# A change to a kernel

A Trainium2 kernel in raw Bass for eight cores. Each change is traced through the code before it is run; then its result is given, and at the end why.

## The inputs

From the reference program:

~~~python
kernel_name = 'mk_hybrid_d1_jaxref_1024_357f7b'
~~~

The reference program's inputs, by name, type and shape, before any split over the cores:

~~~text
L0_attn_a_out: float32 [8, 2048, 1024]
L0_attn_a_W_write: float32 [1024, 1024]
L0_attn_a_W_read: float32 [1024, 1024]
L0_attn_a_W_beta: float32 [8, 1024]
L0_attn_a_decay: float32 [8]
L0_attn_b_Wqkv: float32 [1024, 3072]
L0_attn_b_Wo: float32 [1024, 1024]
L0_ffn_w_gate: float32 [2816, 1024]
L0_ffn_w_up: float32 [2816, 1024]
L0_ffn_w_down: float32 [1024, 2816]
~~~

## The kernel

This version passes the check below. Parts that the changes do not touch are left out, as marked.

~~~python
import numpy as np
import ml_dtypes
import concourse.bass as bass
import concourse.mybir as mybir
from concourse.bass_utils import run_bass_kernel_spmd
from contextlib import ExitStack
F32 = mybir.dt.float32
BF16 = mybir.dt.bfloat16
U16 = mybir.dt.uint16
U32 = mybir.dt.uint32
AF = mybir.ActivationFunctionType
ALU = mybir.AluOpType
AX = mybir.AxisListType
T = 2048
D = 1024
NT = 16
H = 8
DHB = 64
II = 2816
NI = 22
LN_EPS = 1e-5
M23 = 8388608.0
M22 = 4194304.0
QC0 = M22 * 4.0 / 3.0
QSC = float(np.sqrt(M22 / 6.0))
BFNP = np.dtype(ml_dtypes.bfloat16)
def host_constants():
# ... lines 28 to 31 left out
    c["eye8"] = np.tile(np.eye(128, dtype=np.float32), (1, 8)).astype(BFNP)
# ... lines 33 to 43 left out
    for nm, tab in (("ropec", np.cos(freqs)), ("ropes", np.sin(freqs))):
        c[nm] = np.ascontiguousarray(
            tab.reshape(NT, 128, HD2).transpose(1, 0, 2).reshape(128, NT * HD2)).astype(BFNP)
    return c
CONST_SPECS = [
    ("eye128", [128, 128], BF16), ("eye8", [128, 1024], BF16),
# ... lines 50 to 54 left out
SEMS = [
# ... lines 56 to 63 left out
    "a_xnTpe", "a_bpe", "a_kTpe", "a_kbTpe", "a_vpe", "a_upe", "a_utpe", "a_atpe", "a_zpe", "a_ype",
    "a_kcdpe", "a_vnpe", "a_ope", "a_spe", "a_oTpe", "a_pj",
    "a_rstd", "a_xn", "a_xnT", "a_sq", "a_be", "a_rn", "a_kT", "a_kbT", "a_z", "a_yu", "a_kcd", "a_vn", "a_o",
    "a_s", "a_oT", "a_ut", "a_ssq",
    "a_mv", "a_nb", "a_n2", "a_cols", "a_beta", "a_kn", "a_kb", "a_kd", "a_kde", "a_vb", "a_um", "a_y0", "a_at",
    "a_res",
    "q_in0", "q_in1", "q_in2", "q_t", "q_sq", "q_done", "q_tr0", "q_tr1", "q_out0", "q_out1",
# ... lines 71 to 79 left out
    def __init__(self, eng, sem):
        self.eng, self.sem, self.n = eng, sem, 0
    def mark(self, instr):
        instr.then_inc(self.sem, 1)
        self.n += 1
    def sync(self):
        self.eng.wait_ge(self.sem, self.n)
class Mem:
    def __init__(self, nc, ctx):
        self.x_in = nc.dram_tensor("x", [T, D], F32, kind="ExternalInput").ap()
        self.w = {}
        for name, shape in (("Ww", [D, D]), ("Wr", [D, D]), ("Wb", [H, D]), ("decay_t", [128, H]),
                            ("Wqkv", [D, 3 * D]), ("Wo", [D, D]), ("wg", [II, D]), ("wu", [II, D]),
                            ("wd", [D, II])):
            self.w[name] = nc.dram_tensor(name, shape, F32, kind="ExternalInput").ap()
        self.consts_d = {}
        for name, shape, dt_ in CONST_SPECS:
            self.consts_d[name] = nc.dram_tensor(name, shape, dt_, kind="ExternalInput").ap()
        self.y_out = nc.dram_tensor("y", [T, D], F32, kind="ExternalOutput").ap()
        self.scr = {}
        for name, shape, dt_ in (("wgT", [128, 8, II], BF16), ("wuT", [128, 8, II], BF16),
                                 ("wdT", [128, NI, D], BF16), ("qkv16", [D, 3 * D], BF16),
                                 ("wo16", [D, D], BF16), ("aob", [T, D], BF16), ("xr", [T, D], F32)):
            self.scr[name] = nc.dram_tensor(name + "_scr", shape, dt_, kind="Internal").ap()
        def sbuf(st, name, shape, dt_):
            return st.enter_context(nc.sbuf_tensor(name, shape, dt_))
# ... lines 106 to 108 left out
        with ExitStack() as st:
            def units(name, n=1):
                return [sbuf(st, name + str(k), [128, 1024], BF16) for k in range(n)]
            self.JUNK = sbuf(st, "junk", [128, 1024], BF16)
            tables = self.JUNK[:].bitcast(F32)
# ... lines 114 to 130 left out
            self.QT = [sbuf(st, "qtrans%d" % k, [128, 2048], BF16) for k in range(2)]
            self.XNA = units("a_xn", 4)
            self.XNTA, self.KN, self.KB, self.KT, self.KBT = (units(n)[0] for n in ("a_xnT", "a_kn", "a_kb", "a_kT", "a_kbT"))
            self.KC, self.KD, self.VB, self.KDE, self.AT = (units(n, 3) for n in ("a_kc", "a_kd", "a_vb", "a_kde", "a_at"))
            self.UM, self.UTM, self.RZ, self.KCD, self.VN, self.OA, self.OT = (
                units(n)[0] for n in ("a_um", "a_utm", "a_rz", "a_kcd", "a_vn", "a_o", "a_oT"))
# ... lines 137 to 165 left out
        self.PS = ctx.enter_context(nc.psum_tensor("PS", [128, 4096], F32))
        self.S = {name: ctx.enter_context(nc.semaphore(name)) for name in SEMS}
    def bankf(self, i, ncols=512):
        return self.PS[:, 512 * i:512 * i + ncols]
    def bankb(self, i, ncols=1024):
        return self.PS[:].bitcast(BF16)[:, 1024 * i:1024 * i + ncols]
    def pairf(self, i):
        return self.PS[:, 512 * i:512 * i + 1024]
    def headf(self, i, h):
        return self.PS[:, 512 * i + h * 128:512 * i + h * 128 + 128]
    def xs(self, n, half):
        return self.X[:, n * D + half * 512:n * D + half * 512 + 512]
    def hc(self, a, n=1):
        return self.HC[:, a:a + n]
    def col(self, n, a, w=8):
        return self.COLS[:, (n % 4) * 96 + a:(n % 4) * 96 + a + w]
    def qtasks(self):
        tasks = []
        for src, dst in (("wg", "wgT"), ("wu", "wuT")):
            s4 = self.w[src].rearrange("(r two p) d -> r p two d", p=128, two=2)
            for r in range(11):
                tasks.append((s4[r], 1024, self.scr[dst][:, :, r * 256:(r + 1) * 256]))
        s4 = self.w["wd"].rearrange("(r two p) i -> r p two i", p=128, two=2)
        for r in range(4):
            for lo, w in ((0, 1024), (1024, 1024), (2048, 768)):
                tasks.append((s4[r][:, :, lo:lo + w], w,
                              self.scr["wdT"][:, lo // 128:(lo + w) // 128, r * 256:(r + 1) * 256]))
        return tasks
    def qro(self, n):
        return self.BA[:, n * 512:(n + 1) * 512]
    def kro(self, n):
        return self.BB[:, n * 512:(n + 1) * 512]
    def vpk(self, kt):
        base = 8192 + (kt // 2) * 520
        return (self.BB if kt % 2 == 0 else self.BA)[:, base:base + 520]
    def aoT(self, hh):
        return self.BC[0:64, hh * 2048:(hh + 1) * 2048]
    def pT(self, b):
        return self.MED[:, b * 1024:(b + 1) * 1024]
NQ = 34
def barrier(eng, m, k):
    eng.drain().then_inc(m.S["bar"], 1)
    eng.wait_ge(m.S["bar"], 5 * k)
def sync_program(sp, m):
    S = m.S
    sp.dma_start(out=m.CST["eye128"][:], in_=m.consts_d["eye128"]).then_inc(S["eye_in"], 16)
    tasks = m.qtasks()
    def load(i):
        src, w, _ = tasks[i]
        sp.dma_start(out=m.QST[i % 3][:, 0:2 * w].rearrange("p (two d) -> p two d", d=w),
                     in_=src).then_inc(S["q_in%d" % (i % 3)], 16)
# ... lines 217 to 237 left out
                         ).then_inc(S["q_out%d" % ((i - 1) % 2)], 16)
    barrier(sp, m, 1)
    sync_ffn(sp, m, 0)
    barrier(sp, m, 2)
    sync_attn_b(sp, m)
    barrier(sp, m, 3)
    sync_ffn(sp, m, 1)
    barrier(sp, m, 4)
def sync_ffn(sp, m, rep):
    S = m.S
    xr = m.scr["xr"].rearrange("(n p) d -> n p d", p=128)
    y = (xr if rep == 0 else m.y_out.rearrange("(n p) d -> n p d", p=128))
    WG3, WU3 = (w[:].rearrange("p (c i) -> p c i", i=II) for w in (m.WG, m.WU))
    WD3 = m.WD[:].rearrange("p (c d) -> p c d", d=D)
    if rep == 0:
        sp.wait_ge(S["q_out0"], 16 * NQ // 2)
        sp.wait_ge(S["q_out1"], 16 * NQ // 2)
        for k in range(6):
            sp.wait_ge(S["x_st%d" % k], 16 * ((NT - k + 5) // 6))
    else:
        sp.wait_ge(S["x_st"], 16 * NT)
    t0 = 16 * rep
    sp.dma_start(out=m.XI[:], in_=xr[0]).then_inc(S["f_xin"], 16)
    for c in range(6):
        lo, hi = 512 * c, min(512 * c + 512, II)
        sp.dma_start(out=WG3[:, :, lo:hi], in_=m.scr["wgT"][:, :, lo:hi]).then_inc(S["f_w%d" % c], 16)
        sp.dma_start(out=WU3[:, :, lo:hi], in_=m.scr["wuT"][:, :, lo:hi]).then_inc(S["f_w%d" % c], 16)
        if c == 0:
            sp.wait_ge(S["f_ln"], t0 + 1)
            sp.dma_start(out=m.XI[:], in_=xr[1]).then_inc(S["f_xin"], 16)
    for k in range(2):
        sp.dma_start(out=WD3[:, 11 * k:11 * k + 11, :],
                     in_=m.scr["wdT"][:, 11 * k:11 * k + 11, :]).then_inc(S["f_wd%d" % k], 16)
    for t in range(NT + 3):
        if 0 <= t - 3 < NT:
            sp.wait_ge(S["f_res"], t0 + t - 2)
            sp.dma_start(out=y[t - 3], in_=m.XR[:]).then_inc(S["f_out"], 16)
        if t + 2 < NT:
            sp.wait_ge(S["f_ln"], t0 + t + 2)
            sp.dma_start(out=m.XI[:], in_=xr[t + 2]).then_inc(S["f_xin"], 16)
        if 0 <= t - 2 < NT:
            if t0 + t >= 3:
                sp.wait_ge(S["f_out"], 16 * (t0 + t - 2))
            if rep == 0 and t >= 3:
                sp.wait_ge(S["f_ssq"], t - 2)
            sp.dma_start(out=m.XR[:], in_=xr[t - 2]).then_inc(S["f_rin"], 16)
    sp.wait_ge(S["f_out"], 16 * (t0 + NT))
def sync_attn_b(sp, m):
    S = m.S
    qkv_r = m.scr["qkv16"].rearrange("(c p) e -> p c e", p=128)
    wo_5d = m.scr["wo16"].rearrange("(a c p) (hf q) -> a p c hf q", p=64, c=8, q=512)
    aob_r = m.scr["aob"].rearrange("(n p) d -> p n d", p=128)
    sp.wait_ge(S["precast"], 32)
    xr = m.scr["xr"].rearrange("(g n p) d -> g p n d", p=128, n=4)
    for g in range(4):
        sp.dma_start(out=m.X[:, g * 4096:(g + 1) * 4096].rearrange("p (n d) -> p n d", d=D),
                     in_=xr[g]).then_inc(S["x_ld%d" % g], 16)
    for hp in range(2):
        for part in range(3):
            sp.wait_ge(S["b_pj"], 16 * (3 * hp + part))
            if part == 0:
                sp.wait_ge(S["b_wope"], 32 * hp)
            col = part * 1024 + hp * 512
            for c4 in range(2):
                sp.dma_start(out=m.MED[:, c4 * 2048:(c4 + 1) * 2048].rearrange("p (c q) -> p c q", q=512),
                             in_=qkv_r[:, 4 * c4:4 * c4 + 4, col:col + 512]).then_inc(S["b_w"], 16)
        for half in range(2):
            sp.wait_ge(S["b_pj"], 48 * (hp + 1))
            sp.wait_ge(S["b_wope"], 32 * hp + 16 * half)
            sp.dma_start(out=m.MED[0:64, 4096:8192].rearrange("p (c q) -> p c q", q=512),
                         in_=wo_5d[hp, :, :, half]).then_inc(S["b_wo"], 16)
            for n in range(NT):
                j = half * NT + n
                slot = m.BC[:, 16384 + (n % 2) * 512:16384 + (n % 2) * 512 + 512]
                if hp == 0:
                    sp.wait_ge(S["b_woev"], j + 1)
                    sp.dma_start(out=aob_r[:, n, half * 512:half * 512 + 512],
                                 in_=slot).then_inc(S["b_aos%d" % (n % 2)], 16)
                else:
                    if j == 0:
                        sp.wait_ge(S["b_aos0"], 16 * 16)
                        sp.wait_ge(S["b_aos1"], 16 * 16)
                    sp.wait_ge(S["b_woev"], 32 + j - 1) if j >= 2 else sp.wait_ge(S["b_ao"], 32)
                    sp.dma_start(out=slot, in_=aob_r[:, n, half * 512:half * 512 + 512]
                                 ).then_inc(S["b_aol%d" % (n % 2)], 16)
def pool_program(po, m):
    S = m.S
    own = Own(po, S["own_pool"])
    x_t = m.x_in.rearrange("(n p) d -> n p d", p=128)
    xr = m.scr["xr"].rearrange("(n p) d -> n p d", p=128)
    def load_x(n):
        po.dma_start(out=m.XA[n % 6][:], in_=x_t[n]).then_inc(S["x_in%d" % (n % 6)], 16)
    load_x(0)
    for r in range(16):
        src = m.w["Ww" if r < 8 else "Wr"].rearrange("(c p) d -> c p d", p=128)[r % 8]
        if r >= 8:
            po.wait_ge(S["wt_pe"], r - 7)
        po.dma_start(out=pool_wslot(m, r), in_=src).then_inc(S["wl%d" % (r % 8)], 16)
        if r == 3:
            load_x(1)
            po.dma_start(out=m.hc(0, 8), in_=m.w["decay_t"]).then_inc(S["decay_in"], 16)
    po.wait_ge(S["wt_pe"], 9)
    po.dma_start(out=pool_wslot(m, 0)[0:H], in_=m.w["Wb"]).then_inc(S["wb_in"], 16)
    load_x(2)
    for t in range(-1, NT + 2):
        if t + 1 < NT:
            n = t + 1
            po.wait_ge(S["a_beta"], n + 1)
            po.wait_ge(S["a_rn"], n + 1)
            own.mark(po.tensor_tensor(out=m.col(n, 56), in0=m.col(n, 48), in1=m.col(n, 24), op=ALU.mult))
            po.tensor_tensor(out=m.col(n, 72), in0=m.col(n, 48), in1=m.HC[:, 48:56], op=ALU.mult)
            own.sync()
            own.mark(po.tensor_tensor(out=m.col(n, 64), in0=m.col(n, 56), in1=m.HC[:, 40:48], op=ALU.mult))
            own.sync()
            po.drain().then_inc(S["a_cols"], 1)
        if t == 3:
            for src, dst in (("Wqkv", "qkv16"), ("Wo", "wo16")):
                po.dma_start(out=m.scr[dst], in_=m.w[src]).then_inc(S["precast"], 16)
        if 0 <= t - 2 < NT:
            n = t - 2
            po.wait_ge(S["a_res"], 2 * (n + 1))
            po.dma_start(out=xr[n], in_=m.XA[n % 6][:]).then_inc(S["x_st%d" % (n % 6)], 16)
        if t + 4 < NT:
            n = t + 4
            if n >= 6:
                po.wait_ge(S["x_st%d" % (n % 6)], 16 * (n // 6))
                po.wait_ge(S["a_ssq"], n - 5)
            load_x(n)
    for k in range(1, 5):
        barrier(po, m, k)
def pool_wslot(m, r):
    buf = (m.QOUT + m.QT)[(r % 8) // 2]
    return buf[:, (r % 2) * 1024:(r % 2) * 1024 + 1024]
def pe_program(pe, m):
    S = m.S
    eye = m.CST["eye128"]
    pe.wait_ge(S["eye_in"], 16)
    for r in range(16):
        pe.wait_ge(S["wl%d" % (r % 8)], 16 * (r // 8 + 1))
        if r >= 4:
            pe.wait_ge(S["wt_ac"], r - 3)
        for c in range(8):
            i = pe.transpose(m.bankb(2 + r % 4)[:, c * 128:(c + 1) * 128],
                             pool_wslot(m, r)[:, c * 128:(c + 1) * 128], eye[:])
        i.then_inc(S["wt_pe"], 1)
    pe.wait_ge(S["wb_in"], 16)
    pe.wait_ge(S["wt_ac"], 13)
    for c in range(8):
        i = pe.transpose(m.bankb(2)[:, c * 8:c * 8 + 8], pool_wslot(m, 0)[0:H, c * 128:(c + 1) * 128], eye[0:H, 0:H])
    i.then_inc(S["wt_pe"], 1)
    pe_attn_a(pe, m)
    barrier(pe, m, 1)
    pe_ffn(pe, m, 0)
    barrier(pe, m, 2)
    pe_attn_b(pe, m)
    barrier(pe, m, 3)
    pe_ffn(pe, m, 1)
    barrier(pe, m, 4)
def hs(t, h):
    return t[:, h * 128:(h + 1) * 128]
def pe_prepare_a(pe, m, n):
    S, eye = m.S, m.CST["eye128"]
    pe.wait_ge(S["a_xn"], n + 1)
    if n:
        pe.wait_ge(S["a_at"], 2 * n)
    for c in range(8):
        i = pe.transpose(hs(m.bankb(0), c), hs(m.XNA[n % 4], c), eye[:])
    i.then_inc(S["a_xnTpe"], 1)
    yield
    if n == 0:
        pe.wait_ge(S["wt_ac"], 17)
    pe.wait_ge(S["a_xnT"], n + 1)
    for kc in range(8):
        i = pe.matmul(m.bankf(1, 8), hs(m.XNTA, kc), m.WB[:, kc * 8:kc * 8 + 8], start=(kc == 0), stop=(kc == 7))
    i.then_inc(S["a_bpe"], 1)
    yield
    pe.wait_ge(S["a_be"], n + 1)
    pe.wait_ge(S["a_kn"], n + 1)
    for c in range(8):
        i = pe.transpose(hs(m.bankb(1), c), hs(m.KN, c), eye[:])
    i.then_inc(S["a_kTpe"], 1)
    yield
    pe.wait_ge(S["a_xnT"], n + 1)
    if n >= 2:
        pe.wait_ge(S["a_vn"], 2 * (n - 2) + 1)
    pe.wait_ge(S["a_kb"], n + 1)
    for c in range(8):
        i = pe.transpose(hs(m.bankb(0), c), hs(m.KB, c), eye[:])
    i.then_inc(S["a_kbTpe"], 1)
    yield
    for half in range(2):
        if n >= 2:
            pe.wait_ge(S["a_o" if half == 0 else "a_s"], 2 * (n - 2) + 1)
        for kc in range(8):
            a = kc * 1024 + half * 512
            i = pe.matmul(m.bankf(6 + half), hs(m.XNTA, kc), m.WW[:, a:a + 512], start=(kc == 0), stop=(kc == 7))
        i.then_inc(S["a_vpe"], 1)
    yield
    pe.wait_ge(S["a_kT"], n + 1)
    pe.wait_ge(S["a_kbT"], n + 1)
    for half in range(2):
        pe.wait_ge(S["a_vb"], 2 * n + half + 1)
        for h in range(4 * half, 4 * half + 4):
            i = pe.matmul(hs(m.bankf(6 + half), h % 4), hs(m.KT, h), hs(m.KBT, h), start=True, stop=True)
        i.then_inc(S["a_upe"], 1)
    yield
    for half in range(2):
        if half == 0 and n >= 2:
            pe.wait_ge(S["a_s"], 2 * (n - 2) + 2)
        elif half == 0:
            pe.wait_ge(S["a_kT"], n + 1)
        elif n >= 2:
            pe.wait_ge(S["a_oT"], n - 1)
        for h in range(4 * half, 4 * half + 4):
            i = pe.matmul(hs(m.bankf(1 - half), h % 4), hs(m.KT, h), hs(m.KT, h), start=True, stop=True)
        i.then_inc(S["a_atpe"], 1)
    for half in range(2):
        pe.wait_ge(S["a_um"], 2 * n + half + 1)
        pe.wait_ge(S["wt_ac"], 17) if n == 0 else pe.wait_ge(S["a_z"], 12 * n)
        pe.matmul(m.bankf(2 + half), m.CST["neye"][:], m.CST["eye8"][:, 0:512], start=True, stop=False)
        for h in range(4 * half, 4 * half + 4):
            i = pe.matmul(hs(m.bankf(2 + half), h % 4), hs(m.UM, h), eye[:], start=False, stop=(h % 4 == 3))
        i.then_inc(S["a_utpe"], 1)
    yield
def pe_sequence_a(pe, m, n):
    S, eye, r = m.S, m.CST["eye128"], n % 3
    Y = m.YB[n % 2]
    pe.wait_ge(S["a_yu"], 12 * (n + 1))
    for half in range(2):
        pe.wait_ge(S["a_um"], 2 * min(n + 1, NT - 1) + 2)
        if n:
            pe.wait_ge(S["a_res"], 2 * (n - 1) + half + 1)
        for h in range(4 * half, 4 * half + 4):
            i = pe.matmul(hs(m.bankf(6 + half), h % 4), hs(m.KC[r], h), hs(Y, h), start=True, stop=True)
        i.then_inc(S["a_kcdpe"], 1)
    yield
    for half in range(2):
        heads = range(4 * half, 4 * half + 4)
        if half == 0:
            if n + 2 < NT:
                pe.wait_ge(S["a_xnT"], n + 3)
            pe.wait_ge(S["a_at"], 2 * min(n + 2, NT))
        elif n + 2 < NT:
            pe.wait_ge(S["a_kT"], n + 3)
        pe.wait_ge(S["a_kcd"], 2 * (n + 1))
        pe.wait_ge(S["a_vb"], 2 * (n + 1))
        if n:
            pe.wait_ge(S["a_s"], 2 * (n - 1) + half + 1)
        for h in heads:
            pe.matmul(hs(m.bankf(half), h % 4), hs(Y, h), hs(m.VB[r], h), start=True, stop=False)
            i = pe.matmul(hs(m.bankf(half), h % 4), hs(m.KCD, h), hs(m.SST, h), start=False, stop=True)
        i.then_inc(S["a_vnpe"], 1)
        yield
        pe.wait_ge(S["a_vn"], 2 * n + half + 1)
        pe.wait_ge(S["a_kde"], n + 1)
        pe.wait_ge(S["a_at"], 2 * n + 2)
        pe.wait_ge(S["a_kd"], n + 1)
        if half == 0:
            pe.wait_ge(S["a_kcd"], 2 * n + 2)
            o_bank, s_bank = m.bankf(6), m.bankf(7)
        else:
            if n + 2 < NT:
                pe.wait_ge(S["a_kbT"], n + 3)
            o_bank, s_bank = m.bankf(0), m.bankf(1)
        for h in heads:
            pe.matmul(hs(o_bank, h % 4), hs(m.KDE[r], h), hs(m.SST, h), start=True, stop=False)
            i = pe.matmul(hs(o_bank, h % 4), hs(m.AT[r], h), hs(m.VN, h), start=False, stop=True)
        i.then_inc(S["a_ope"], 1)
        for h in heads:
            pe.matmul(hs(s_bank, h % 4), hs(m.KD[r], h), hs(m.VN, h), start=True, stop=False)
            i = pe.matmul(hs(s_bank, h % 4), hs(m.CTDE, h), hs(m.SST, h), start=False, stop=True)
        i.then_inc(S["a_spe"], 1)
        yield
    pe.wait_ge(S["a_o"], 2 * n + 2)
    for c in range(8):
        i = pe.transpose(hs(m.bankb(0), c), hs(m.OA, c), eye[:])
    i.then_inc(S["a_oTpe"], 1)
    yield
    pe.wait_ge(S["a_oT"], n + 1)
    for half in range(2):
        pe.wait_ge(S["a_um"], 2 * min(n + 3, NT))
        pe.wait_ge(S["a_o" if half == 0 else "a_s"], 2 * n + 1)
        pe.matmul(m.bankf(6 + half), eye[:], m.XNA[n % 4][:, half * 512:(half + 1) * 512], start=True, stop=False)
        for kc in range(8):
            a = kc * 1024 + half * 512
            i = pe.matmul(m.bankf(6 + half), hs(m.OT, kc), m.WR[:, a:a + 512], start=False, stop=(kc == 7))
        i.then_inc(S["a_pj"], 1)
    yield
def pe_attn_a(pe, m):
    S, eye = m.S, m.CST["eye128"]
    pe.wait_ge(S["const_in"], 16 * (len(CONST_SPECS) - 1))
    for t in range(-1, NT + 1):
        prep = pe_prepare_a(pe, m, t + 1) if t + 1 < NT else iter(())
        seq = pe_sequence_a(pe, m, t - 1) if t >= 1 else iter(())
        Y = m.YB[t % 2]
        for j in range(6):
            if 0 <= t < NT:
                for half in range(2):
                    k = 12 * t + 2 * j + half
                    if j == 0:
                        pe.wait_ge(S["a_y0"], t + 1)
                        pe.wait_ge(S["a_ut"], 2 * t + 2)
                    else:
                        pe.wait_ge(S["a_yu"], k - 1)
                    b = m.bankf(2 + half)
                    pe.matmul(b, eye[:], m.CST["eye8"][:, 0:512], start=True, stop=False)
                    for h in range(4 * half, 4 * half + 4):
                        i = pe.matmul(hs(b, h % 4), hs(Y, h), hs(m.UTM, h), start=False, stop=(h % 4 == 3))
                    i.then_inc(S["a_zpe"], 1)
            next(prep, None)
            if 0 <= t < NT:
                for half in range(2):
                    k = 12 * t + 2 * j + half
                    pe.wait_ge(S["a_z"], k + 1)
                    if t and j == 0:
                        pe.wait_ge(S["a_yu"], 12 * t)
                    b = m.bankf(4 + half)
                    pe.matmul(b, eye[:], Y[:, half * 512:(half + 1) * 512], start=True, stop=False)
                    for h in range(4 * half, 4 * half + 4):
                        i = pe.matmul(hs(b, h % 4), hs(m.RZ, h), hs(Y, h), start=False, stop=(h % 4 == 3))
                    i.then_inc(S["a_ype"], 1)
            next(seq, None)
        for _ in prep:
            pass
        for _ in seq:
            pass
def pe_ffn(pe, m, rep):
    S, eye = m.S, m.CST["eye128"]
    t0 = 16 * rep
    for t in range(-1, NT + 2):
        for c in range(6):
            if 0 <= t < NT:
                k = 6 * (t0 + t) + c
                cols = 512 if c < 5 else 256
                if t == 0:
                    pe.wait_ge(S["f_w%d" % c], 32 * (rep + 1))
                if c == 0:
                    pe.wait_ge(S["f_xT"], t0 + t + 1)
                if k >= 2:
                    pe.wait_ge(S["f_h"], k - 1)
                g, u = m.bankf(2 * (k % 2), cols), m.bankf(2 * (k % 2) + 1, cols)
                xT = m.XQT[t % 2]
                for kc in range(8):
                    a = kc * II + c * 512
# ... lines 582 to 615 left out
    S, t0 = m.S, 16 * rep
# ... lines 617 to 627 left out
def pe_attn_b(pe, m):
    S, eye = m.S, m.CST["eye128"]
    qTh, kTh = m.MED2[:, 0:2048], m.MED2[:, 2048:4096]
    ZRB = m.BB[0:1, 13312:14336]
    def replicate(u):
        pe.wait_ge(S["b_z"], u + 1)
        if u >= 1:
            pe.wait_ge(S["b_zb"], u)
        for sub in range(2):
            i = pe.matmul(m.bankf(sub)[0:64, :], m.CST["ones_col"][:], ZRB[:, sub * 512:(sub + 1) * 512],
                          start=True, stop=True)
        i.then_inc(S["b_zpe"], 1)
# ... lines 640 to 680 left out
                def pv(kt):
                    pe.wait_ge(S["b_exp"], 16 * u + kt + 1)
                    for sub in range(2):
                        i = pe.matmul(m.bankf(6 + sub)[0:65, :], m.vpk(kt)[:, hh * 65:hh * 65 + 65],
                                      m.pT(kt % 3)[:, sub * 512:(sub + 1) * 512],
                                      start=(kt == 0), stop=(kt == NT - 1))
                    i.then_inc(S["b_pv"], 1)
# ... lines 688 to 720 left out
def act_program(ac, m):
    S = m.S
# ... lines 723 to 767 left out
def act_sigma_a(ac, m, own, n):
    S = m.S
    ac.wait_ge(S["a_mv"], n + 1)
    own.mark(ac.activation(out=m.col(n, 14, 1), in_=m.col(n, 13, 1), func=AF.Ln, bias=m.COLS[:, 382:383]))
    own.sync()
    ac.activation(out=m.col(n, 14, 1), in_=m.col(n, 14, 1), func=AF.Exp, scale=-0.5).then_inc(S["a_rstd"], 1)
def act_normalise_a(ac, m, n):
    S = m.S
    ac.wait_ge(S["a_rstd"], n + 1)
    ac.wait_ge(S["a_nb"], n + 1)
    if n >= 4:
        ac.wait_ge(S["a_pj"], 2 * (n - 3))
    ac.activation(out=m.XNA[n % 4][:], in_=m.XA[n % 6][:], func=AF.Identity, bias=m.col(n, 15, 1),
                  scale=m.col(n, 14, 1)).then_inc(S["a_xn"], 1)
def act_prepare_a(ac, m, own, n):
    S = m.S
# ... lines 784 to 787 left out
    if n:
        ac.wait_ge(S["a_n2"], n)
    ac.wait_ge(S["a_xn"], n + 1)
    ac.activation(out=m.NSQ[:], in_=m.XNA[n % 4][:], func=AF.Square).then_inc(S["a_sq"], 1)
    act_qsquare(ac, m, 2 * n)
# ... lines 793 to 820 left out
def act_qsquare(ac, m, i):
    S, w = m.S, 2 * m.qtasks()[i][1]
    ac.wait_ge(S["q_t"], i + 1)
    if i:
        ac.wait_ge(S["q_done"], i)
    ac.activation(out=m.QSQ[:, 0:w], in_=m.QST[i % 3][:, 0:w], func=AF.Square, scale=QSC).then_inc(S["q_sq"], 1)
def act_sequence_a(ac, m, n):
    S = m.S
    for half in range(2):
        ac.wait_ge(S["a_kcdpe"], 2 * n + half + 1)
        if n:
            ac.wait_ge(S["a_vnpe"], 2 * n)
        ac.copy(out=m.KCD[:, half * 512:(half + 1) * 512], in_=m.bankf(6 + half)).then_inc(S["a_kcd"], 1)
    yield
    for half in range(2):
        c = slice(half * 512, (half + 1) * 512)
        ac.wait_ge(S["a_vnpe"], 2 * n + half + 1)
        if n:
            ac.wait_ge(S["a_spe"], 2 * (n - 1) + half + 1)
        ac.copy(out=m.VN[:, c], in_=m.bankf(half)).then_inc(S["a_vn"], 1)
        yield
        ac.wait_ge(S["a_spe"], 2 * n + half + 1)
        ac.copy(out=m.SST[:, c], in_=m.bankf(7 if half == 0 else 1)).then_inc(S["a_s"], 1)
        ac.wait_ge(S["a_ope"], 2 * n + half + 1)
        if n:
            ac.wait_ge(S["a_oTpe"], n)
# ... lines 847 to 853 left out
def act_attn_a(ac, m, own):
    S = m.S
    for t in range(-1, NT + 1):
        prep = act_prepare_a(ac, m, own, t + 1) if t + 1 < NT else iter(())
        seq = act_sequence_a(ac, m, t - 1) if t >= 1 else iter(())
        Y = m.YB[t % 2]
# ... lines 860 to 887 left out
def act_residual_sum(ac, m, n):
    ac.wait_ge(m.S["a_res"], 2 * n + 2)
    if n:
        ac.wait_ge(m.S["a_ssq"], n)
    act_sumsq(ac, m, m.XA[n % 6][:], m.JUNK[:], n).then_inc(m.S["a_ssq"], 1)
def act_sigma(ac, m, own, k):
    ac.wait_ge(m.S["ln_var"], k)
    own.mark(ac.activation(out=m.STAT[:, 80:96], in_=m.STAT[:, 80:96], func=AF.Ln))
    own.sync()
    ac.activation(out=m.STAT[:, 48:64], in_=m.STAT[:, 80:96], func=AF.Exp, scale=-0.5).then_inc(m.S["ln_exp"], 1)
def act_sumsq(ac, m, x, junk, n):
    return ac.activation(out=junk, in_=x, func=AF.Square, accum_out=m.STAT[:, 16 + n:17 + n])
def act_finish_tile(ac, m, n, done):
    ac.wait_ge(m.S[done[0]], done[1])
    ac.dma_start(out=m.scr["xr"].rearrange("(n p) d -> n p d", p=128)[n],
                 in_=m.X[:, n * D:(n + 1) * D]).then_inc(m.S["x_st"], 16)
    ac.drain()
    act_sumsq(ac, m, m.X[:, n * D:(n + 1) * D], m.JUNKB[:], n)
def act_ffn(ac, m, rep):
    S, t0 = m.S, 16 * rep
    ac.wait_ge(S["ln_rstd"], 1 + 2 * rep)
    def silu(t, c):
        if not 0 <= t < NT:
            return
        k = 6 * (t0 + t) + c
        cols = 512 if c < 5 else 256
        ac.wait_ge(S["f_gu"], k + 1)
        if k >= 2:
            ac.wait_ge(S["f_h"], k - 1)
        ac.activation(out=m.SIL[k % 2][:, 0:cols], in_=m.bankf(2 * (k % 2), cols),
                      func=AF.Silu).then_inc(S["f_silu"], 1)
    def hT(t, c):
        if not 0 <= t < NT:
            return
        w = 1024 if c < 2 else 768
        ac.wait_ge(S["f_hTpe"], 3 * (t0 + t) + c + 1)
        if c == 0 and t0 + t:
            ac.wait_ge(S["f_dn"], t0 + t)
        ac.copy(out=m.HQT[:, c * 1024:c * 1024 + w], in_=m.bankb(6 + c % 2)[:, 0:w]).then_inc(S["f_hT"], 1)
# ... lines 927 to 960 left out
def act_attn_b(ac, m):
    S = m.S
# ... lines 963 to 974 left out
def dve_program(v, m):
    S = m.S
# ... lines 977 to 985 left out
                    op0=ALU.mult).then_inc(S["dk_dve"], 1)
    for h in range(H):
        e1 = m.E12[:, (h % 2) * 128:(h % 2) * 128 + 128]
        if h >= 2:
            v.wait_ge(S["dk_act"], 2 + 2 * (h - 1))
        v.tensor_tensor(out=m.COLS[:, 380 + h % 2:381 + h % 2], in0=m.hc(16 + h), in1=m.CST["iota_colp1"][:],
                        op=ALU.mult).then_inc(S["dk_dve"], 1)
        v.wait_ge(S["dk_act"], 3 + 2 * h)
        v.tensor_tensor(out=hs(m.MASKU, h), in0=e1, in1=m.CST["m_up_s_neg"][:], op=ALU.mult)
        v.tensor_tensor(out=hs(m.MASKA, h), in0=e1, in1=m.CST["m_up_i"][:], op=ALU.mult)
        v.tensor_scalar(out=hs(m.CTDE, h), in0=m.CST["eye128"][:], scalar1=m.hc(56 + h), scalar2=None,
                        op0=ALU.mult).then_inc(S["dk_dve"], 1)
    v.wait_ge(S["dk_act"], 18)
    own.mark(v.tensor_copy(out=m.COLS[:, 383:384], in_=m.COLS[:, 382:383]))
    own.sync()
    dve_statistics_a(v, m, own, 1)
    dve_shift_a(v, m, 0)
    dve_attn_a(v, m, own)
    barrier(v, m, 1)
    dve_layernorm(v, m, own, 1)
    dve_ffn(v, m, own, 0)
    barrier(v, m, 2)
    dve_layernorm(v, m, own, 2)
    dve_attn_b(v, m, own)
    barrier(v, m, 3)
    dve_layernorm(v, m, own, 3)
    dve_ffn(v, m, own, 1)
    barrier(v, m, 4)
def dve_layernorm(v, m, own, k):
    STAT = m.STAT
    own.sync()
    own.mark(v.tensor_tensor(out=STAT[:, 0:16], in0=STAT[:, 0:16], in1=STAT[:, 64:80], op=ALU.add))
    own.sync()
    own.mark(v.tensor_scalar(out=STAT[:, 32:48], in0=STAT[:, 0:16], scalar1=-1.0 / D, scalar2=None, op0=ALU.mult))
    own.sync()
    own.mark(v.tensor_tensor(out=STAT[:, 80:96], in0=STAT[:, 32:48], in1=STAT[:, 32:48], op=ALU.mult))
    own.sync()
    own.mark(v.scalar_tensor_tensor(out=STAT[:, 80:96], in0=STAT[:, 16:32], scalar=1.0 / D, in1=STAT[:, 80:96],
                                    op0=ALU.mult, op1=ALU.subtract))
    own.sync()
    own.mark(v.tensor_scalar(out=STAT[:, 80:96], in0=STAT[:, 80:96], scalar1=LN_EPS, scalar2=None, op0=ALU.add))
    v.drain().then_inc(m.S["ln_var"], 1)
    v.wait_ge(m.S["ln_exp"], k)
    own.mark(v.tensor_tensor(out=STAT[:, 32:48], in0=STAT[:, 32:48], in1=STAT[:, 48:64], op=ALU.mult))
    own.mark(v.memset(STAT[:, 0:16], 0.0))
    own.mark(v.memset(STAT[:, 64:80], 0.0))
    own.sync()
    v.drain().then_inc(m.S["ln_rstd"], 1)
def ln_apply(v, m, n, out):
    return v.tensor_scalar(out=out, in0=m.X[:, n * D:(n + 1) * D], scalar1=m.STAT[:, 48 + n:49 + n],
                           scalar2=m.STAT[:, 32 + n:33 + n], op0=ALU.mult, op1=ALU.add)
def resid(v, m, n, half, src, x):
    acc = n if half == 0 else 64 + n
    return v.scalar_tensor_tensor(out=x, in0=src, scalar=1.0, in1=x, op0=ALU.mult,
                                  op1=ALU.add, accum_out=m.STAT[:, acc:acc + 1])
def blocks(ap):
    return ap.rearrange("p (b k) -> p b k", k=16)
def spread(col, w=16):
    nb = col.shape[1]
    return col.rearrange("p (b o) -> p b o", o=1).broadcast_to((128, nb, w))
def dve_quant_weights(v, m, own):
    S, tasks = m.S, m.qtasks()
    def cols(i):
        a, nb = (i % 2) * 384, tasks[i][1] // 8
        return (m.QCOL[:, a + 128 * k:a + 128 * k + nb] for k in range(3))
    for i in range(NQ + 1):
        if i < NQ:
            src = m.QST[i % 3][:, 0:2 * tasks[i][1]]
            amax, sc, inv = cols(i)
            v.wait_ge(S["q_in%d" % (i % 3)], 16 * (i // 3 + 1))
            own.mark(v.tensor_reduce(out=amax.rearrange("p (b o) -> p b o", o=1), in_=blocks(src), axis=AX.X,
                                     op=ALU.max, apply_absolute_value=True))
            yield
            own.sync()
            own.mark(v.tensor_scalar(out=sc, in0=amax, scalar1=1.0 / 6.0, scalar2=1e-12, op0=ALU.mult, op1=ALU.max))
            own.sync()
            own.mark(v.reciprocal(out=inv, in_=sc))
            yield
            own.sync()
            v.tensor_tensor(out=blocks(src), in0=blocks(src), in1=spread(inv), op=ALU.mult).then_inc(S["q_t"], 1)
            yield
        if i:
            k = i - 1
            src, out = m.QST[k % 3][:, 0:2 * tasks[k][1]], m.QOUT[k % 2][:, 0:2 * tasks[k][1]]
            sq = m.QSQ[:, 0:2 * tasks[k][1]]
            amax, sc, inv = cols(k)
            v.wait_ge(S["q_sq"], k + 1)
            own.mark(v.scalar_tensor_tensor(out=src, in0=sq, scalar=QC0, in1=src, op0=ALU.add, op1=ALU.add))
            yield
            if k >= 2:
                v.wait_ge(S["q_tr%d" % (k % 2)], 32 * (k // 2))
            else:
                v.wait_ge(S["wt_pe"], 17)
            own.sync()
            own.mark(v.scalar_tensor_tensor(out=out, in0=sq, scalar=QC0, in1=src, op0=ALU.add, op1=ALU.subtract))
            yield
            own.sync()
            v.scalar_tensor_tensor(out=blocks(out), in0=blocks(out), scalar=-1.0, in1=spread(sc), op0=ALU.mult,
                                   op1=ALU.mult).then_inc(S["q_done"], 1)
            v.wait_ge(S["q_done"], k + 1)
            yield
def dve_statistics_a(v, m, own, n):
    S = m.S
    v.wait_ge(S["x_in%d" % (n % 6)], 16 * (n // 6 + 1))
    x = m.XA[n % 6]
    v.bn_stats(out=m.col(n, 0, 6), in_=x[:, 0:512])
    own.mark(v.bn_stats(out=m.col(n, 6, 6), in_=x[:, 512:1024]))
    own.sync()
    v.bn_aggr(out=m.col(n, 12, 2), in_=m.col(n, 0, 12)).then_inc(S["a_mv"], 1)
def dve_shift_a(v, m, n):
    S = m.S
    v.wait_ge(S["a_rstd"], n + 1)
    v.wait_ge(S["a_mv"], n + 1)
    v.scalar_tensor_tensor(out=m.col(n, 15, 1), in0=m.col(n, 12, 1), scalar=-1.0, in1=m.col(n, 14, 1),
                           op0=ALU.mult, op1=ALU.mult).then_inc(S["a_nb"], 1)
def dve_scaled(v, m, out, n, a):
    return v.tensor_tensor(out=out.rearrange("p (h q) -> p h q", q=128),
                           in0=m.XNA[n % 4][:].rearrange("p (h q) -> p h q", q=128),
                           in1=spread(m.col(n, a), 128), op=ALU.mult)
def dve_attn_a(v, m, own):
    S = m.S
    quant = dve_quant_weights(v, m, own)
    def q(k):
        for _ in range(k):
            next(quant, None)
    def resid_a(n):
        for half in range(2):
            v.wait_ge(S["a_pj"], 2 * n + half + 1)
            resid(v, m, n, half, m.bankf(6 + half), m.XA[n % 6][:, half * 512:(half + 1) * 512]
                  ).then_inc(S["a_res"], 1)
    q(3)
    for t in range(-1, NT + 1):
        n, r = t + 1, (t + 1) % 3
        prep = n < NT
        if t >= 2:
            resid_a(t - 2)
        q(3)
        if prep:
            v.wait_ge(S["a_sq"], n + 1)
            own.mark(v.tensor_reduce(out=m.col(n, 32).rearrange("p (h o) -> p h o", o=1),
                                     in_=m.NSQ[:].rearrange("p (h q) -> p h q", q=128), axis=AX.X, op=ALU.add))
            own.sync()
            v.tensor_scalar(out=m.col(n, 32), in0=m.col(n, 32), scalar1=1e-24, scalar2=None,
                            op0=ALU.max).then_inc(S["a_n2"], 1)
        q(1)
        if prep:
            v.wait_ge(S["a_be"], n + 1)
            own.mark(v.tensor_scalar(out=m.col(n, 16), in0=m.col(n, 16), scalar1=1.0, scalar2=None, op0=ALU.add))
            own.sync()
            v.reciprocal(out=m.col(n, 24), in_=m.col(n, 16)).then_inc(S["a_beta"], 1)
            v.wait_ge(S["a_rn"], n + 1)
            v.wait_ge(S["a_xn"], n + 1)
            if n:
                v.wait_ge(S["a_kTpe"], n)
                v.wait_ge(S["a_kbTpe"], n)
            if n >= 3:
                v.wait_ge(S["a_spe"], 2 * (n - 2))
            dve_scaled(v, m, m.KN[:], n, 48).then_inc(S["a_kn"], 1)
            v.wait_ge(S["a_cols"], n + 1)
            dve_scaled(v, m, m.KB[:], n, 56).then_inc(S["a_kb"], 1)
        q(2)
        if prep:
            dve_scaled(v, m, m.KC[r][:], n, 64)
            dve_scaled(v, m, m.KD[r][:], n, 72).then_inc(S["a_kd"], 1)
            v.wait_ge(S["a_kT"], n + 1)
            v.tensor_tensor(out=m.KDE[r][:], in0=m.KT[:], in1=m.DEALL[:], op=ALU.mult).then_inc(S["a_kde"], 1)
        q(2)
        if prep:
            for half in range(2):
                v.wait_ge(S["a_vpe"], 2 * n + half + 1)
                v.tensor_tensor(out=m.VB[r][:, half * 512:(half + 1) * 512].rearrange("p (h q) -> p h q", q=128),
                                in0=m.bankf(6 + half).rearrange("p (h q) -> p h q", q=128),
                                in1=spread(m.col(n, 24 + 4 * half, 4), 128), op=ALU.mult).then_inc(S["a_vb"], 1)
        q(2)
        if prep:
            for half in range(2):
                c = slice(half * 512, (half + 1) * 512)
                v.wait_ge(S["a_upe"], 2 * n + half + 1)
                if n:
                    v.wait_ge(S["a_utpe"], 2 * n)
                v.tensor_tensor(out=m.UM[:, c], in0=m.bankf(6 + half), in1=m.MASKU[:, c],
                                op=ALU.mult).then_inc(S["a_um"], 1)
            v.wait_ge(S["a_um"], 2 * n + 2)
            if n >= 2:
                v.wait_ge(S["a_vnpe"], 2 * (n - 1))
            v.tensor_tensor(out=m.YB[n % 2][:], in0=m.UM[:], in1=m.CST["eye8"][:], op=ALU.add).then_inc(S["a_y0"], 1)
            for half in range(2):
                c = slice(half * 512, (half + 1) * 512)
                v.wait_ge(S["a_atpe"], 2 * n + half + 1)
                v.tensor_tensor(out=m.AT[r][:, c], in0=m.bankf(1 - half), in1=m.MASKA[:, c],
                                op=ALU.mult).then_inc(S["a_at"], 1)
        if t + 3 < NT:
            dve_statistics_a(v, m, own, t + 3)
        if t + 2 < NT:
            dve_shift_a(v, m, t + 2)
        q(2)
    resid_a(NT - 1)
    for _ in quant:
        pass
def dve_ffn(v, m, own, rep):
    S, t0, QC = m.S, 16 * rep, m.FCOL
    ha, hsc, hi = QC[:, 0:176], QC[:, 176:352], QC[:, 352:528]
    xa, xs, xi = QC[:, 528:592], QC[:, 592:656], QC[:, 656:720]
    def mult(t, c):
        if not 0 <= t < NT:
            return
        k = 6 * (t0 + t) + c
        cols = 512 if c < 5 else 256
        v.wait_ge(S["f_silu"], k + 1)
        v.tensor_tensor(out=m.HF[t % 2][:, c * 512:c * 512 + cols], in0=m.bankf(2 * (k % 2) + 1, cols),
                        in1=m.SIL[k % 2][:, 0:cols], op=ALU.mult).then_inc(S["f_h"], 1)
    def scales(src, amax, sc, inv):
        own.mark(v.tensor_reduce(out=amax.rearrange("p (b o) -> p b o", o=1), in_=blocks(src), axis=AX.X,
                                 op=ALU.max, apply_absolute_value=True))
        own.sync()
        own.mark(v.tensor_scalar(out=sc, in0=amax, scalar1=1.0 / 6.0, scalar2=1e-12, op0=ALU.mult, op1=ALU.max))
        own.sync()
        own.mark(v.reciprocal(out=inv, in_=sc))
        own.sync()
    for t in range(-1, NT + 3):
        H, hn, xn = m.HF[(t - 1) % 2], t0 + t - 1, t0 + t + 1
        hid, inp = 0 <= t - 1 < NT, t + 1 < NT
        if 0 <= t - 3 < NT:
            n = t0 + t - 3
            v.wait_ge(S["f_dn"], n + 1)
            v.wait_ge(S["f_rin"], 16 * (n + 1))
            own.mark(resid(v, m, t - 3, 0, m.bankf(4), m.XR[:, 0:512]))
            resid(v, m, t - 3, 1, m.bankf(5), m.XR[:, 512:1024]).then_inc(S["f_res"], 1)
        if hid:
            v.wait_ge(S["f_h"], 6 * (hn + 1))
            scales(H[:], ha, hsc, hi)
        mult(t, 0)
        if hid:
            v.tensor_tensor(out=blocks(H[:]), in0=blocks(H[:]), in1=spread(hi), op=ALU.mult).then_inc(S["f_th"], 1)
        mult(t, 1)
        if inp:
            v.wait_ge(S["f_ln"], xn + 1)
            scales(m.XN[:], xa, xs, xi)
            v.tensor_tensor(out=blocks(m.XN[:]), in0=blocks(m.XN[:]), in1=spread(xi),
                            op=ALU.mult).then_inc(S["f_tx"], 1)
        mult(t, 2)
        if hid:
            v.wait_ge(S["f_sqh"], hn + 1)
            own.mark(v.scalar_tensor_tensor(out=H[:], in0=m.SH[:], scalar=QC0, in1=H[:], op0=ALU.add, op1=ALU.add))
        mult(t, 3)
        if inp:
            v.wait_ge(S["f_sqx"], xn + 1)
            own.mark(v.scalar_tensor_tensor(out=m.XN[:], in0=m.SX[:], scalar=QC0, in1=m.XN[:],
                                            op0=ALU.add, op1=ALU.add))
            if xn:
                v.wait_ge(S["f_xTpe"], xn)
            own.sync()
            own.mark(v.scalar_tensor_tensor(out=m.XQ[:], in0=m.SX[:], scalar=QC0, in1=m.XN[:],
                                            op0=ALU.add, op1=ALU.subtract))
        mult(t, 4)
        if hid:
            if hn:
                v.wait_ge(S["f_hTpe"], 3 * hn)
            own.sync()
            own.mark(v.scalar_tensor_tensor(out=m.HQ[:], in0=m.SH[:], scalar=QC0, in1=H[:],
                                            op0=ALU.add, op1=ALU.subtract))
        if inp:
            own.sync()
            v.scalar_tensor_tensor(out=blocks(m.XQ[:]), in0=blocks(m.XQ[:]), scalar=-1.0, in1=spread(xs),
                                   op0=ALU.mult, op1=ALU.mult).then_inc(S["f_xq"], 1)
        mult(t, 5)
        if hid:
            own.sync()
            v.scalar_tensor_tensor(out=blocks(m.HQ[:]), in0=blocks(m.HQ[:]), scalar=-1.0, in1=spread(hsc),
                                   op0=ALU.mult, op1=ALU.mult).then_inc(S["f_hq"], 1)
def dve_attn_b(v, m, own):
    S = m.S
    qTh, kTh = m.MED2[:, 0:2048], m.MED2[:, 2048:4096]
    t1, t2 = m.BB[:, 14336:14848], m.BB[:, 14848:15360]
    ZB = m.BC[0:64, 16384:17408]
    ZR = m.BB[:, 14336:16384].bitcast(F32)[0:1, :]
    ZRB = m.BB[0:1, 13312:14336]
    pvb = m.BA[0:64, 12352:13376]
    scx = m.BB[:, 14336:15360].bitcast(F32)
    def epilogue(u):
        v.wait_ge(S["b_pv"], 16 * (u + 1))
        if u:
            v.wait_ge(S["b_ao"], u)
            v.wait_ge(S["b_zpe"], u)
        v.tensor_copy(out=pvb, in_=m.PS[0:64, 3072:4096])
        v.tensor_copy(out=ZR, in_=m.PS[64:65, 3072:4096]).then_inc(S["b_epi"], 1)
        v.wait_ge(S["b_epi"], u + 1)
        own.mark(v.reciprocal(out=ZR, in_=ZR))
        own.sync()
        v.tensor_copy(out=ZRB, in_=ZR).then_inc(S["b_z"], 1)
    def normalise(u):
        hh, qtc = (u // 2) % 8, u % 2
        v.wait_ge(S["b_zpe"], u + 1)
        v.tensor_copy(out=ZB, in_=m.PS[0:64, 0:1024]).then_inc(S["b_zb"], 1)
        v.wait_ge(S["b_zb"], u + 1)
        v.tensor_tensor(out=m.aoT(hh)[:, qtc * 1024:(qtc + 1) * 1024], in0=pvb, in1=ZB,
                        op=ALU.mult).then_inc(S["b_ao"], 1)
# ... lines 1283 to 1362 left out
def build_program():
    nc = bass.Bass("TRN2", target_bir_lowering=False)
    with ExitStack() as ctx:
        m = Mem(nc, ctx)
        with nc.Block() as blk:
            blk.tensor(lambda e: pe_program(e, m))
            blk.vector(lambda e: dve_program(e, m))
            blk.scalar(lambda e: act_program(e, m))
            blk.gpsimd(lambda e: pool_program(e, m))
            blk.sync(lambda e: sync_program(e, m))
    return nc
def kernel(L0_attn_a_out, L0_attn_a_W_write, L0_attn_a_W_read, L0_attn_a_W_beta,
           L0_attn_a_decay, L0_attn_b_Wqkv, L0_attn_b_Wo, L0_ffn_w_gate,
# ... lines 1376 to 1378 left out
    decay_t = np.ascontiguousarray(
        np.tile(np.asarray(L0_attn_a_decay, dtype=np.float32)[None, :], (128, 1)))
# ... lines 1381 to 1394 left out
    res = run_bass_kernel_spmd(nc, in_maps, core_ids=list(range(8)))
    return np.stack([res.results[i]["y"] for i in range(8)], axis=0)
~~~

## The check

Each version is built for the chip and then run in the instruction-level simulator with its race detector on. The run must end, and the outputs must be finite and agree with the reference within bounds. A version can fail by a data race, a semaphore race, a deadlock, NaN or inf, wrong values, a read of memory that it has not written, or a refusal by the build. The simulator fills memory that was never written with NaN and refuses most reads of bytes that still belong to an earlier tile.

## Change 1, to the kernel above

~~~diff
--- before.py
+++ after.py
@@ -350,6 +350,11 @@
             own.mark(po.tensor_tensor(out=m.col(n, 64), in0=m.col(n, 56), in1=m.HC[:, 40:48], op=ALU.mult))
             own.sync()
             po.drain().then_inc(S["a_cols"], 1)
+            po.wait_ge(S["a_xn"], n + 1)
+            if n >= 3:
+                po.wait_ge(S["a_spe"], 2 * (n - 2))
+            scaled_keys(po, m, m.KC[n % 3][:], n, 64)
+            scaled_keys(po, m, m.KD[n % 3][:], n, 72).then_inc(S["a_kd"], 1)
         if t == 3:
             for src, dst in (("Wqkv", "qkv16"), ("Wo", "wo16")):
                 po.dma_start(out=m.scr[dst], in_=m.w[src]).then_inc(S["precast"], 16)
@@ -1098,8 +1103,8 @@
     v.wait_ge(S["a_mv"], n + 1)
     v.scalar_tensor_tensor(out=m.col(n, 15, 1), in0=m.col(n, 12, 1), scalar=-1.0, in1=m.col(n, 14, 1),
                            op0=ALU.mult, op1=ALU.mult).then_inc(S["a_nb"], 1)
-def dve_scaled(v, m, out, n, a):
-    return v.tensor_tensor(out=out.rearrange("p (h q) -> p h q", q=128),
+def scaled_keys(e, m, out, n, a):
+    return e.tensor_tensor(out=out.rearrange("p (h q) -> p h q", q=128),
                            in0=m.XNA[n % 4][:].rearrange("p (h q) -> p h q", q=128),
                            in1=spread(m.col(n, a), 128), op=ALU.mult)
 def dve_attn_a(v, m, own):
@@ -1139,15 +1144,15 @@
                 v.wait_ge(S["a_kTpe"], n)
                 v.wait_ge(S["a_kbTpe"], n)
             if n >= 3:
-                v.wait_ge(S["a_spe"], 2 * (n - 2))
-            dve_scaled(v, m, m.KN[:], n, 48).then_inc(S["a_kn"], 1)
+                v.wait_ge(S["a_vnpe"], 2 * (n - 2))
+            scaled_keys(v, m, m.KN[:], n, 48).then_inc(S["a_kn"], 1)
             v.wait_ge(S["a_cols"], n + 1)
-            dve_scaled(v, m, m.KB[:], n, 56).then_inc(S["a_kb"], 1)
+            scaled_keys(v, m, m.KB[:], n, 56).then_inc(S["a_kb"], 1)
         q(2)
         if prep:
-            dve_scaled(v, m, m.KC[r][:], n, 64)
-            dve_scaled(v, m, m.KD[r][:], n, 72).then_inc(S["a_kd"], 1)
             v.wait_ge(S["a_kT"], n + 1)
+            if n >= 3:
+                v.wait_ge(S["a_ope"], 2 * (n - 2))
             v.tensor_tensor(out=m.KDE[r][:], in0=m.KT[:], in1=m.DEALL[:], op=ALU.mult).then_inc(S["a_kde"], 1)
         q(2)
         if prep:
~~~

### Trace

1. Hunks in order.
 - Hunk 1: `pool_program`, `t+1 < NT` block, after the `a_cols` drain. It adds waits on `a_xn` and (n >= 3) `a_spe`, then Pool writes `KC[n % 3]` and `KD[n % 3]`, reading `XNA[n % 4]` and columns 64 and 72. The second write increments `a_kd`.
 - Hunk 2: `dve_scaled` becomes `scaled_keys` with the engine as a parameter.
 - Hunk 3: the DVE wait before `KN` changes from `a_spe` to `a_vnpe`. The DVE writes of `KC`/`KD` and the DVE `a_kd` increment are removed. A wait on `a_ope` is added before `KDE`.

2. Operands on Pool. `XNA`, `KC`, `KD` and `COLS` are SBUF and no PSUM is touched, so the ban on GpSimd access to PSUM does not apply. All operands span 128 partitions with the broadcast in a free dimension. `scaled_keys` is defined at module level, and its remaining DVE callers use the new name and signature.

3. Pool's inputs. Column 64 is written under `own.mark` and followed by `own.sync()`. Is column 72 safe, having no mark? It is issued before the marked column 64 instruction, and between it and its reader stand both that `own.sync()` and `po.drain()`. The Trainium skill's PSUM page says a drain waits for the engine to go fully idle. Each Q7 core also reads only its own 16 partitions here. `XNA[n % 4]` is written by ACT in `act_normalise_a`, which increments `a_xn`; Pool waits for `n + 1`. Closed.

4. Overwriting Pool's inputs. ACT rewrites `XNA[n % 4]` for tile n+4 after `a_pj >= 2(n+1)`. PE reaches `a_pj` of tile n only past `pe.wait_ge(S["a_kd"], n + 1)`, and Pool's read for `KD` raises that count, with the `KC` read before it. Columns 64 and 72 are rewritten only by Pool itself, four tiles later. Closed.

5. Overwriting `KC`/`KD`. For n = 3 Pool waits `a_spe >= 2`, both state matmul groups of tile 0. These read `KD[0]`, and PE issued the `KC[0]` matmuls of tile 0 before them; the TensorE page states that matmuls complete in program order. For n = 15 the wait is 26, both groups of tile 12. Closed.

6. DVE waits that changed. The old `a_spe >= 2(n-2)` covered every three-slot buffer DVE writes.
 - `KN`, `KB`: readers are transposes, waited by `a_kTpe >= n` and `a_kbTpe >= n`.
 - `VB[r]`: last read by the `a_vnpe` groups of tile n-3; the new `a_vnpe >= 2(n-2)` covers both halves.
 - `KDE[r]`, `AT[r]`: last read by the `a_ope` groups of tile n-3; the new `a_ope >= 2(n-2)` precedes both writes in DVE order.

7. Deadlock? At n = 3 (t = 2) Pool waits for `a_spe` of tile 0, which PE issues in its loop at t = 1. That sequence needs preparation up to tile 2: `a_xnT >= 3`, `a_kT >= 3`, `a_kbT >= 3`, `a_kd >= 1`. Pool delivers `a_cols` 3 in the previous trip, and `a_cols` 4 comes before the new wait. At n = 15 `a_spe >= 26` belongs to tile 12, PE loop t = 13, while Pool's own increments for tiles up to 14 are already out. `load_x(t + 4)` is delayed but DVE asks for tile t+3, issued one trip earlier; tile 2 is loaded before the loop. No cycle appears in the printed lines.

8. Who orders PE's reads of the new producer? `KD[r]` is read in the `a_spe` groups after `pe.wait_ge(S["a_kd"], n + 1)`. That closes `KD`.

9. `KC[r]` is read earlier, in the first block of `pe_sequence_a`: `pe.matmul(... hs(m.KC[r], h), hs(Y, h) ...)`. Its waits are `a_yu >= 12 * (n + 1)`, `a_um >= 2 * min(n + 1, NT - 1) + 2`, and `a_res`. The `a_kd` wait for tile n comes later in the same generator; the latest one PE passed is `a_kd >= n`, from tile n-1. Before the change, DVE wrote `KC` ahead of `UM`, so `a_um` covered it. Does `a_um` still reach Pool's write?

10. First trip, n = 0: PE waits `a_um >= 4`, so `UM` of tile 1. DVE reaches that after `v.wait_ge(S["a_cols"], 2)`. Pool's second `a_cols` increment is on a drain issued after `KC[0]` and `KD[0]` of tile 0, so the write is finished. Ordered by this indirect path.
 Middle, n = 7: `a_um >= 18` is tile 8, after `a_cols >= 9`, whose drain follows Pool's tile 7 writes. Ordered.
 n = 14: `a_um >= 32` is tile 15, after `a_cols >= 16`, whose drain follows Pool's tile 14 writes. Ordered.

11. Last trip, n = 15: `min(16, 15)` gives `a_um >= 32`, tile 15 itself. DVE's last `a_cols` wait is 16. Pool raises `a_cols` to 16 before `scaled_keys(po, m, m.KC[n % 3][:], n, 64)` for n = 15, so that edge covers nothing of the write to `KC[0]`. There is no later `a_cols` increment.

12. Other edges for n = 15.
 - `a_res` (29 and 30) comes from DVE's `resid_a(14)`, which follows `a_pj` of tile 14; PE passed only `a_kd >= 15` for that.
 - `a_yu >= 192` rests on PE's and ACT's iterations of tile 15. Their printed PE waits are `a_y0`, `a_ut`, `a_yu` and `a_z`, none raised by Pool. `act_attn_a` is partly left out, so its exact waits stay unseen; nothing printed gives ACT a reason to wait on `a_kd`.
 - `x_in` cannot help: `load_x(15)` is issued at t = 11, before Pool's tile 15 work at t = 14.
 - `x_st` increments after it are awaited by Pool and, past barrier 1, by the sync engine.
 
 So Pool's write of `KC[0]` for tile 15 and PE's read in the `a_kcdpe` matmuls of tile 15 have no printed ordering edge. In time Pool probably finishes first, since six iteration steps lie between, but nothing waits for it.

13. Weighing. Steps 3 to 8 close, and the `KC` read closes for tiles 0 to 14 only through the next tile's `a_cols`. At tile 15 that path is gone. Values would likely come out right by timing, so the expected failure is the race detector reporting Pool's write of `KC[0]` against PE's read. The remaining doubt is an unseen ACT wait.

Verdict before the run: it fails with a data race (chance of passing: 10 in 100).

### Result

The version failed with a data race.

~~~text
RaceCondition: Single-core race (core 0)
READ(a_kc0) without proper synchronization with prior op WRITE(a_kc0) which is Pool instruction #131, but this READ is only synchronized with Pool instructions through #130.
Prior Instruction I-27523 :  PL TensorTensor out=[dt.bfloat16@a_kc0_set:[[1024, 128], [1, 1024]]] in=[dt.bfloat16@a_xn3_set:[[1024, 128], [1, 1024]], dt.float32@cols_set+352:[[384, 128], [1, 8], [0, 128]]] op=AluOpType.mult 
Current Instruction I-5752 :  PE Matmult out=[dt.float32@PS_set+3072:[[4096, 128], [1, 128]]] in=[dt.bfloat16@a_y1_set:[[1024, 128], [1, 128]], dt.bfloat16@a_kc0_set:[[1024, 128], [1, 128]]] start_tensor_calc=True stop_tensor_calc=True tile_size=(128, 128) tile_position=(0, 0) 
~~~

## Trying a fix

Steps 9, 11 and 12 already found this. Pool #131 writes `KC[0]` for tile 15 (`a_xn3`, column 3 * 96 + 64 = 352); PE's read reaches only #130, consistent with the `a_cols` drain before it. The `KC` read needs its own `a_kd` wait.

~~~diff
--- before.py
+++ after.py
@@ -469,4 +469,5 @@
     Y = m.YB[n % 2]
     pe.wait_ge(S["a_yu"], 12 * (n + 1))
+    pe.wait_ge(S["a_kd"], n + 1)
     for half in range(2):
         pe.wait_ge(S["a_um"], 2 * min(n + 1, NT - 1) + 2)
~~~

The `KD` write that raises `a_kd` follows the `KC` write on Pool, so count n + 1 covers both buffers before the first `KC` matmul, tile 15 included. The risk is a deadlock, since PE now waits earlier. Pool's tile n needs only `a_spe` of tile n - 3, `a_xn` and column inputs prepared before this sequence, so no cycle appears. All `a_kd` increments come from Pool in order. A race in unprinted ACT lines remains a small doubt. Chance of passing: 91 in 100.

The patched version passed the check.

The run confirms that one `a_kd` wait ends the race and builds no deadlock; it was not run on a chip. It cures the fault and keeps both writes on Pool. The `KC` matmuls now also wait for the `KD` write, and the later `a_kd` wait in the same generator is redundant. The forecast's "needs only" is false: Pool's queue also passes `a_res`, `x_st` and `a_ssq` waits in earlier trips, none of which closes a cycle.

## Why change 1 failed

The deciding rule, from the code and the message: a read of what another engine wrote needs a wait, or a chain of waits through other engines, that reaches an increment ordered after the write it reads. In the original kernel DVE wrote `KC` before `UM` on its own queue, so `a_um >= 32` covered the last tile too. The Trainium skill's architecture page calls unsynchronized access a real hazard, so a chip could use stale tile 12 keys; not run.

The trace in hindsight. Step 11 decided it, and steps 9 and 10 prepared it; their counts 4, 18 and 32 recount correctly, as do 26 in step 7 and 29, 30 and 192 in step 12.

One clause of step 12 has no explicit `wait_ge` on Pool behind it: it says Pool awaits the `x_st` increments that come after the tile 15 write. Pool's last `wait_ge` on `x_st` is before `load_x(15)` at t = 11, and its tile 15 write is at t = 14, so in the printed lines only the sync engine has a `wait_ge` for those stores, past barrier 1. The conclusion of step 12 stands.

Step 12 rested partly on left-out lines of `act_attn_a`. The message settles that doubt: nothing ordered PE past Pool's #130. The passing run of the patched version gives no failure for the overwrite and deadlock paths closed in steps 4 to 7. Step 13's view that values would come out right by timing was not tested by itself. The trace named no second fault, and none showed.

To carry over. When a producer moves to another engine, trace each consumer's waits, direct or through other engines, to an increment that the new producer makes after the write, and test the last trip separately where a `min(...)` clamp ends an ordering borrowed from the next tile.
